# A change to a kernel

A Trainium2 kernel in raw Bass. Each change is traced through the code before it is run; then its result is given, and at the end why.

## The inputs

The reference program's inputs, by name, type and shape:

~~~text
x: float32 [4, 256, 256]
ctx_1024: float32 [4, 4096, 256]
mask_BxS2_bk0: bool [4, 4096]
L0_xattn_g1: float32 [256]
L0_xattn_b1: float32 [256]
L0_xattn_g2: float32 [256]
L0_xattn_b2: float32 [256]
L0_xattn_Wq: float32 [256, 1024]
L0_xattn_Wkv: float32 [256, 2048]
L0_xattn_Wout: float32 [1024, 256]
L0_attn_Wq: float32 [256, 256]
L0_attn_bq: float32 [256]
L0_attn_Wk: float32 [2, 256, 256]
L0_attn_bk: float32 [2, 256]
L0_attn_Wv: float32 [2, 256, 256]
L0_attn_bv: float32 [2, 256]
L0_attn_Wo: float32 [256, 256]
L0_attn_bo: float32 [256]
L0_attn_ln_g: float32 [256]
L0_attn_ln_b: float32 [256]
L0_ffn_Wqkv: float32 [6, 256, 3072]
L0_ffn_q_scale: float32 [6, 64]
L0_ffn_k_scale: float32 [6, 64]
L0_ffn_Wo: float32 [6, 1024, 256]
L0_ffn_ln_g: float32 [6, 256]
L0_ffn_ln_b: float32 [6, 256]
L0_ffn_W1: float32 [6, 256, 1364]
L0_ffn_b1: float32 [6, 1364]
L0_ffn_W2: float32 [6, 682, 256]
L0_ffn_b2: float32 [6, 256]
~~~

## The kernel

This version passes the check below. Parts that the changes do not touch are left out, as marked.

~~~python
from contextlib import ExitStack
import concourse.bass as bass
import numpy as np
from concourse import mybir
F32 = mybir.dt.float32
F32R = mybir.dt.float32r
I32 = mybir.dt.int32
U8 = mybir.dt.uint8
ALU = mybir.AluOpType
ACT = mybir.ActivationFunctionType
AX = mybir.AxisListType
P = 128
B, T, D = 4, 256, 256
S = 4096
H, DH = 16, 64
INNER = H * DH
PAIRS = H // 2
TT = T // P
KD = D // P
CHUNK = 256
CHUNKS = S // CHUNK
KT = CHUNK // P
GROUP = 4
LAYERS = 6
FF = int(D * 4 * 2 / 3)
FM = (FF + P - 1) // P
FWIDE = [min(P, FF - m * P) for m in range(FM)]
FAT = [sum(FWIDE[:m]) for m in range(FM)]
# ... lines 29 to 34 stand in the diff
HIGH, LOW = 0, 1
PARTS = ((HIGH, HIGH), (LOW, HIGH), (HIGH, LOW))
FAR = 3.0e38
BAND = 1.0e30
QK_SCALE = 8.0
C_LATE = 0
C_ID = C_LATE + 1
# ... lines 42 to 51 left out
V_FG, V_FB, V_B1A, V_B1G = 0, 2, 4, 4 + FM
KINDS = 4 + 2 * FM
ROWS = R_LAYER + KINDS * LAYERS
def constants():
# ... lines 56 to 69 left out
    scale = base[None, :] ** ((t - T // 2) / np.float32(WINDOW // 2))[:, None]
    scale = np.concatenate([scale, scale], -1).astype(np.float32)
    sign = np.where(np.arange(DH) < DH // 2, -1.0, 1.0).astype(np.float32)
    both = [(np.cos(freqs) * s, np.sin(freqs) * sign * s) for s in (-np.float32(QK_SCALE) * scale, 1.0 / scale)]
    for n, at in enumerate((C_COS, C_SIN)):
# ... lines 75 to 79 left out
class Chain:
    def __init__(self, eng, sem, base=0):
        self.eng, self.sem, self.base, self.n = eng, sem, base, 0
    def link(self, ins):
        self.n += 1
        ins.then_inc(self.sem, 1)
        self.eng.wait_ge(self.sem, self.base + self.n)
def hold(eng, sem):
    eng.sem_inc(sem, 1)
def begin_at(eng, count, sems):
    for sem in sems:
        eng.sem_inc(sem, count)
LINEAR_COUNTS = ("xn_ready", "xnT_full", "xnT_done", "q_full", "q_done", "kv_full", "kv_done",
                 "state_full", "state_done", "out_full", "yn_ready", "ynT_full", "ynT_done", "x_full", "x_done")
LAYER_COUNTS = ("w_high", "w_low", "xT_high", "vec_done", "tables_done", "xT_full", "xT_done", "qkv_full", "qkv_done", "square_done",
# ... lines 95 to 106 stand in the diff
        self.ident = self.const[:, C_ID:C_ID + P]
    def place_linear_weights(self):
        self.lin_place = ExitStack()
        self.wkv_in = self.sb("wkv_in", [P, KD, 2 * INNER], ctx=self.lin_place, side="right")
        self.lin_wq = self.wkv_in[:, 0, 0:KD * D].rearrange("p (k n) -> p k n", k=KD)
        self.lin_wkv = self.wkv_in[:, 1, 0:KD * 4 * D].rearrange("p (k s n c) -> p k s n c", k=KD, s=2, n=2)
        self.lin_wq_in, self.lin_wkv_in = self.sem("lin_wq_in"), self.sem("lin_wkv_in")
        self.lin_counts = [self.sem(f"lin_{n}") for n in LINEAR_COUNTS]
        self.wqk_in, self.wv_in, self.wo_in, self.w1_in, self.w2_in = (
            self.sem(n) for n in ("wqk_in", "wv_in", "wo_in", "w1_in", "w2_in"))
        self.layer_counts = [self.sem(f"loc_{n}") for n in LAYER_COUNTS]
    def load_linear_weights(self, eng):
        io = self.io
        eng.dma_start(self.lin_wq[:, :, :], io["attn_Wq"].rearrange("(k p) n -> p k n", p=P)).then_inc(self.lin_wq_in, 16)
        for s in range(2):
            for n, name in enumerate(("k", "v")):
# ... lines 123 to 136 stand in the diff
        io, one = self.io, bass.ds(i, 1)
        if which in ("qk", "v"):
            src = io["ffn_Wqkv"].rearrange("i (k p) n -> i p k n", p=P)
            at, wide, done = (0, INNER, self.wqk_in) if which == "qk" else (2 * INNER, INNER // 2, self.wv_in)
            for kk in range(KD):
                for j in range(2):
                    cut = slice(at + j * wide, at + (j + 1) * wide)
                    eng.dma_start(self.w_raw[:, kk, cut], src[one, :, kk, cut].rearrange("o p n -> (o p) n"))\
                        .then_inc(done, 16)
        elif which == "wo":
            src = io["ffn_Wo"].rearrange("i (k p) n -> i p k n", p=P)
            for j in range(4):
                eng.dma_start(self.wo[:, 2 * j:2 * j + 2, :], src[one, :, 2 * j:2 * j + 2, :].rearrange("o p k n -> (o p) k n"))\
                    .then_inc(self.wo_in, 16)
# ... lines 151 to 172 stand in the diff
        return ctx.enter_context(self.nc.psum_tensor(name, [P, 8, 512], F32))
    def sem(self, name):
        return self.ctx.enter_context(self.nc.semaphore(name))
def cross_attention(k):
    nc, io = k.nc, k.io
    k.place_linear_weights()
    U = 16
    RING = 4
    ON_ACT = 4
    with ExitStack() as ctx:
        sb = lambda name, shape, dt=F32: k.sb(name, shape, dt, ctx)
        with ExitStack() as shared:
            first = lambda name, shape, dt=F32: k.sb(name, shape, dt, shared)
# ... lines 186 to 204 left out
        bias = sb("bias", [P, CHUNK])
        xn = sb("xn", [P, KT, D])
# ... lines 207 to 231 left out
        ps = k.banks("ps_cross", ctx)
        PROJ, SCORE, TURN, OUT = 0, 2, 4, 6
        PAIR_SCORE, FIRST_SCORE = (SCORE, PROJ), (SCORE, OUT)
        VALUES, FIRST_VALUES = (PROJ, PROJ + 1, SCORE, SCORE + 1), (PROJ, PROJ + 1, PROJ, PROJ + 1)
        sem = k.sem
# ... lines 237 to 240 left out
        any_out, any_in, words_in, wkv_loaded, w_high, w_split = (
            sem(n) for n in ("any_out", "any_in", "words_in", "wkv_loaded", "w_high", "w_split"))
        ctx_in, chunk_mask_in, bias_done = sem("ctx_in"), sem("chunk_mask_in"), sem("bias_done")
        ln_var, ln_rstd, lat_ready, xn_ready = sem("ln_var"), sem("ln_rstd"), sem("lat_ready"), sem("xn_ready")
        lat_full, lat_high, lat_done = sem("lat_full"), sem("lat_high"), sem("lat_done")
        inT_full, inT_done, high_done, parts_done, inT_copied, q_full, q_done = sem("inT_full"), sem("inT_done"), sem("high_done"), sem("parts_done"), sem("inT_copied"), sem("q_full"), sem("q_done")
        k_full, k01_done, k_done, v_full, v_done = sem("k_full"), sem("k01_done"), sem("k_done"), sem("v_full"), sem("v_done")
        s_full, s_read, top_done, alpha_done = sem("s_full"), sem("s_read"), sem("top_done"), sem("alpha_done")
        p_ready, o_scaled, total_done = sem("p_ready"), sem("o_scaled"), sem("total_done")
        pT_full, pT_done, o_full, oT_done = sem("pT_full"), sem("pT_done"), sem("o_full"), sem("oT_done")
        back_full, back_done = sem("back_full"), sem("back_done")
        fin_ready, fin_full, fin_done = sem("fin_ready"), sem("fin_full"), sem("fin_done")
# ... lines 253 to 258 stand in the diff
            return eng.value_load(words[0:1, bass.ds(b, 1)], min_val=0, max_val=2 ** CHUNKS - 1)
        def chunks(eng, bits, body):
            with eng.Fori(0, CHUNKS // GROUP) as g:
                with eng.If((bits >> (g * GROUP)) & (2 ** GROUP - 1)):
                    with eng.Fori(0, GROUP) as n:
# ... lines 264 to 268 left out
        def _(sp):
# ... lines 270 to 290 left out
            for kind, src in sources:
                r, at = kind * LAYERS, shifted.get(kind, 0)
# ... lines 293 to 664 left out
            def norm(ch, src, dst, ln, tiles):
                for i, t in enumerate(tiles):
                    ins = dve.bn_stats(stats[:, i, :], src(t))
                ch.link(ins)
                hold(dve, dve_held)
                for i in range(len(tiles)):
                    ins = dve.bn_aggr(mv[:, i, :], stats[:, i, :])
                ch.link(ins)
                dve.tensor_scalar(var[:, 0:len(tiles)], mv[:, 0:len(tiles), 1], EPS, None, ALU.add).then_inc(ln_var, 1)
                dve.wait_ge(ln_rstd, ln + 1)
                return [dve.tensor_scalar(dst[:, t, :], src(t), mv[:, i, 0:1], rstd[:, i:i + 1], ALU.subtract, ALU.mult)
                        for i, t in enumerate(tiles)]
# ... lines 677 to 987 left out
def linear_parts(k, ps, y_out, sb):
    io = k.io
    U = 16
    C = D
    wq, wkv = k.lin_wq, k.lin_wkv
    wo = sb("lin_wo", [P, KD, C])
    bkv = sb("lin_bkv", [P, 2, 2, C])
    bo = sb("lin_bo", [P, C])
    xnT = sb("lin_xnT", [P, KD, T])
# ... lines 997 to 1008 left out
    KV, TURN, QUERY, STATE, OUT, X, TURN_Y = 2, 4, 4, 5, 6, 7, 7
    sem = k.sem
# ... lines 1011 to 1018 stand in the diff
                sp.dma_start(bkv[:, s, n, :], io[f"attn_b{name}"][s:s + 1, :].broadcast_to([P, C])).then_inc(bias_in, 16)
        sp.dma_start(bo[:, :], io["attn_bo"].rearrange("(o n) -> o n", o=1).broadcast_to([P, C])).then_inc(bias_in, 16)
        sp.dma_start(wo[:, :, :], io["attn_Wo"].rearrange("(k p) n -> p k n", p=P)).then_inc(wo_in, 16)
        for which in ("qk", "v", "wo", "w1"):
            k.load_layer_weights(sp, 0, which)
# ... lines 1024 to 1029 stand in the diff
                pe.wait_ge(xn_ready, 2 * U)
            pe.wait_ge(q_done, u)
# ... lines 1032 to 1036 left out
        def queries(u):
            pe.wait_ge(xnT_done, u + U)
# ... lines 1039 to 1110 left out
    def vector(dve):
        ch = Chain(dve, dve_step)
        xt = lambda b, t: k.x[:, b * TT + t, :]
# ... lines 1114 to 1154 left out
        def add_bias(b):
            both = k.x[:, b * TT:(b + 1) * TT, :]
# ... lines 1157 to 1160 left out
        def add_out(u, b):
            both = k.x[:, b * TT:(b + 1) * TT, :]
# ... lines 1163 to 1170 left out
    def gpsimd(pool):
# ... lines 1172 to 1175 left out
        def root(n, kind):
            pool.wait_ge(ln_var, n + 1)
            pool.tensor_tensor(rstd[:, kind, :], var[:, kind, :], half[:, :], ALU.pow).then_inc(ln_rstd, 1)
        return begin, root
    return sync, tensor, scalar, vector, gpsimd, (SUM_X, SUM_OUT, SUM_Y)
def local_layers(k):
    nc = k.nc
    k.place_layer_weights()
    U = 16
    LAYER = B * U
    SLOTS = 12
    RING = 6
# ... lines 1188 to 1194 stand in the diff
        vec = sb("vec", [P, KINDS])
        xT = sb("xT", [P, 2, KD, T], F32R)
        qk = sb("qk", [P, TT, 2 * INNER])
        v_even = sb("v_even", [P, TT, INNER])
        v_mid = sb("v_mid", [P, 2, INNER])
        work = sb("work", [P, 2, 2 * INNER])
# ... lines 1201 to 1206 left out
        zero = sb("zero_loc", [P, 1])
        top = sb("top_loc", [P, H, TT])
        total = sb("total_loc", [P, H, TT])
        late = sb("late", [P, B * TT, P])
# ... lines 1211 to 1214 left out
        ps = k.banks("ps_loc", ctx)
        y_out = k.layer_counts[-1]
        with ExitStack() as shared:
            linear = linear_parts(k, ps, y_out, lambda name, shape, dt=F32: k.sb(name, shape, dt, shared))
        linear_sync, linear_tensor, linear_scalar, linear_vector, linear_gpsimd, (SUM_X, SUM_OUT, SUM_Y) = linear
# ... lines 1220 to 1229 stand in the diff
        DENSE, WIDE_OUT, FFN_OUT, TURN, OUT = 0, 2, 3, 6, 7
        TURN_QK = (4, 5, 2, 3)
        FINISHED = [slice(0, (B - 1) * TT)] + [slice(t, t + 1) for t in range((B - 1) * TT, B * TT)]
# ... lines 1233 to 1238 stand in the diff
            bank, col = (2 if pair // 2 % 2 else 4) + e, (pair % 2) * T + t * P
            return bank, slice(col, col + P)
        sem = k.sem
        zeros_set = sem("zeros_set")
        (w_high, w_low, xT_high, vec_done, tables_done, xT_full, xT_done, qkv_full, qkv_done, square_done, norm2_done, floor_done,
# ... lines 1244 to 1255 stand in the diff
            return h + 1 if h < PIECES - 1 else LAYER
        block = ctx.enter_context(nc.Block())
        @block.sync
        def _(sp):
# ... lines 1260 to 1262 left out
            def shift(L, b):
                sp.wait_ge(y_mid, L + U * (b + 1))
                sp.dma_start(late[1:P, b * TT:(b + 1) * TT, :], k.y[0:P - 1, b * TT:(b + 1) * TT, P:D]).then_inc(late_in[b], 16)
                sp.dma_start(late[0:1, b * TT + 1, :], k.y[P - 1:P, b * TT, P:D]).then_inc(late_in[b], 16)
            def middle(L, b):
                sp.wait_ge(qkv_done, L + U * (b + 1))
                sp.dma_start(v_mid[0:WINDOW, b % 2, :], v[b % 2][WINDOW:P, 0, :]).then_inc(mid_in[b % 2], 16)
                sp.dma_start(v_mid[WINDOW:P, b % 2, :], v[b % 2][0:WINDOW, 1, :]).then_inc(mid_in[b % 2], 16)
# ... lines 1271 to 1276 stand in the diff
                middle(L, 1)
                shift(L, 0)
                if not first:
# ... lines 1280 to 1289 left out
                if not last:
                    middle(L + LAYER, 0)
# ... lines 1292 to 1307 stand in the diff
                pe.wait_ge(y_out, a + U)
                pe.wait_ge(qkv_done, a)
                for kk in range(KD):
                    for t in range(TT):
                        ins = pe.transpose(ps[:, DENSE + 1, kk * T + t * P:kk * T + (t + 1) * P],
                                           k.y[:, b * TT + t, kk * P:(kk + 1) * P], k.ident)
                ins.then_inc(xT_full, U)
            def project(a, b, j):
# ... lines 1316 to 1321 left out
                col = part * 512 if j < 8 else 2 * INNER + part * 512
# ... lines 1323 to 1374 left out
            def out(a, L, b, g):
# ... lines 1376 to 1380 left out
                for pair in (2 * g, 2 * g + 1):
                    at = (pair % 2) * T
                    for values, t, q0, q1 in ((v[b % 2][:, 0, :], 0, 0, P), (v_mid[:, b % 2, :], 1, 0, WINDOW),
                                              (v[b % 2][:, 1, :], 1, WINDOW, P)):
                        for i in range(2):
                            col = (2 * pair + i) * DH
# ... lines 1387 to 1399 left out
            def turn_xn(a, ahead):
                pe.wait_ge(xn_done, a + U)
                if ahead:
                    pe.wait_ge(qkv_done, a + 2 * U + SLOTS - 1)
                pe.wait_ge(u_done, a)
                for kk in range(KD):
                    for t in range(TT):
                        ins = pe.transpose(ps[:, DENSE, kk * T + t * P:kk * T + (t + 1) * P],
                                           xn[:, t, kk * P:(kk + 1) * P], k.ident)
                ins.then_inc(xnT_full, U)
# ... lines 1410 to 1417 stand in the diff
                    pe.wait_ge(u_done, a + m - 1)
                for part in range(2 if m < FM - 1 else 1):
# ... lines 1420 to 1427 stand in the diff
                    pe.wait_ge(w2_in, a + LAYER)
                pe.wait_ge(u_done, a + U)
                for t in range(TT):
                    for m in range(FM):
                        ins = pe.matmul(ps[:, FFN_OUT, t * D:(t + 1) * D], uT[:, m, t * P:(t + 1) * P], w2[:, m, :],
                                        start=m == 0, stop=m == FM - 1)
                    if before_last and t == 0:
                        shift_last(a + U)
                ins.then_inc(f2_full, U)
# ... lines 1437 to 1449 stand in the diff
                    if t == 0:
                        pe.wait_ge(y_out, a - U + LAYER + U)
# ... lines 1452 to 1458 stand in the diff
                n, nb = L + U * (b + 1), (b + 1) % B
                turn_qk(a, b == 0 and not ffn)
                scores(a, 0)
                if ahead:
# ... lines 1463 to 1590 left out
        def _(act):
# ... lines 1592 to 1604 left out
            def qkv_out(a, b, j):
# ... lines 1606 to 1611 left out
                dst = qk[:, t, part * 512:(part + 1) * 512] if j < 8 else v[b % 2][:, t, part * 512:(part + 1) * 512]
# ... lines 1613 to 1632 left out
            def probs_out(a, pair):
                act.wait_ge(o_full, a + 4 * (pair // 2))
                act.wait_ge(pT_full, a + 2 * pair + 2)
                act.activation(pT[:, pair % 2, :, :, :].rearrange("p i t q -> p (i t q)"), ps[:, TURN, :],
                               ACT.Copy).then_inc(pT_done, 2)
# ... lines 1638 to 1643 left out
            def xn_out(a, L, b):
                if b == 0:
                    act.wait_ge(vec_done, L + LAYER)
# ... lines 1647 to 1655 stand in the diff
                act.wait_ge(f_full, a + after(m, FM - 1))
                p0, col = (0, T) if m < FM - 1 else (DH, 0)
                act.activation(gate[0:n, m % 2, :], ps[p0:p0 + n, DENSE + m % 2, col:col + T], ACT.Gelu,
                               bias=vec[p0:p0 + n, V_B1G + m:V_B1G + m + 1]).then_inc(gate_done, 1 if m < FM - 1 else U - FM + 1)
            def slot(L, b, ffn, ahead, turn, split=False, late=False):
# ... lines 1661 to 1729 left out
                if split:
                    weights_high(L + LAYER, 6)
                    weights_high(L + LAYER, 7)
                    weights_high(L + LAYER, 8)
# ... lines 1734 to 1739 stand in the diff
                    weights_high(L + LAYER, 11)
            def layer(L, first, last):
                slot(L, 0, not first, True, True)
                slot(L, 1, True, True, True)
# ... lines 1744 to 1798 left out
        def _(dve):
# ... lines 1800 to 1806 left out
            def weights_low(L, h):
                dve.wait_ge(w_high, L + after_piece(h))
                kk, cols = piece(h)
                dve.tensor_tensor(wqkv[LOW][:, kk, cols], w_raw[:, kk, cols], wqkv[HIGH][:, kk, cols], ALU.subtract)\
                    .then_inc(w_low, 1 if h < PIECES - 1 else LAYER - PIECES + 1)
            def norms(a, t):
                at = a + 8 * t
# ... lines 1814 to 1819 left out
            def twists(a, L, t, half):
# ... lines 1821 to 1826 left out
                dst, src = (hi, lo) if half else (lo, hi)
# ... lines 1828 to 1830 left out
            def cosines_both(a, t):
                dve.wait_ge(twist_done, a + 8 * t + 8)
                dve.tensor_tensor(by_head(t), by_head(t), cos[:, t, :, :].unsqueeze(2).broadcast_to([P, 2, H, DH]), ALU.mult)\
                    .then_inc(cos_done, 8)
            def cosines(a, t, s):
                dve.wait_ge(twist_done, a + 8 * t + 8)
# ... lines 1837 to 1842 stand in the diff
                dve.tensor_tensor(qk[:, t, cols], qk[:, t, cols], work[:, 1, cols], ALU.add).then_inc(sum_done, 8)
            def scaled_keys(a, b, t):
                dve.wait_ge(rnorm_done, a + 8 * t + 8)
                dve.wait_ge(sum_done, a + 8 * t + 8)
# ... lines 1847 to 1858 left out
            def minima(a, b, pair):
# ... lines 1860 to 1866 left out
                for t in range(TT):
                    band = k.const[:, C_BAND0:C_BAND0 + P] if t == 0 else k.const[:, C_BAND1:C_BAND1 + P]
                    for e in range(2):
                        h = 2 * pair + e
                        bank, cols = score_at(pair, e, t)
                        ins = dve.tensor_tensor_reduce(
                            out=prob[:, 2 * (pair % RING) + e, t, :], in0=ps[:, bank, cols], in1=band,
                            scale=rnorm[:, b % 2, t, h:h + 1], scalar=FAR, op0=ALU.add, op1=ALU.min,
# ... lines 1875 to 1892 left out
            def add_attention(a, b):
                dve.wait_ge(y_full, a + U)
                both = k.y[:, b * TT:(b + 1) * TT, :]
                dve.tensor_tensor(both, ps[:, WIDE_OUT, :].rearrange("p (t c) -> p t c", t=TT), both, ALU.add).then_inc(y_mid, U)
            def halves(b, t, last):
                return (k.y[:, b * TT + t, 0:P], ps[:, TURN, t * P:(t + 1) * P] if last else late[:, b * TT + t, :])
# ... lines 1899 to 1905 stand in the diff
                    for n, part in enumerate(halves(b, t, last)):
# ... lines 1907 to 1914 left out
                dve.tensor_scalar(var[:, :], mv[:, :, 1], EPS, None, ALU.add).then_inc(ln_var, U)
            def normal(a, b, last=False):
                dve.wait_ge(xnT_full, a)
                dve.wait_ge(ln_rstd, a + U)
                for t in range(TT):
                    for n, part in enumerate(halves(b, t, last)):
# ... lines 1921 to 1926 stand in the diff
                    dve.wait_ge(f2_full, a)
                dve.wait_ge(gate_done, a + after(m, FM - 1))
                dve.scalar_tensor_tensor(out=uT[0:n, m, :], in0=ps[0:n, DENSE + m % 2, 0:T],
                                         scalar=vec[0:n, V_B1A + m:V_B1A + m + 1], in1=gate[0:n, m % 2, :],
                                         op0=ALU.add, op1=ALU.mult).then_inc(u_done, 1 if m < FM - 1 else U - FM + 1)
            def add_ffn(a, b):
                dve.wait_ge(b2_done, a + U)
                dve.wait_ge(f2_full, a + U)
                both = k.y[:, b * TT:(b + 1) * TT, :]
                dve.tensor_tensor(both, ps[:, FFN_OUT, :].rearrange("p (t c) -> p t c", t=TT), both, ALU.add).then_inc(y_out, U)
            def layer_vectors(L, i):
                dve.wait_ge(gate_done, L)
                dve.wait_ge(u_done, L)
                kinds = k.cols[:, R_LAYER:ROWS].rearrange("p (v i) -> p v i", i=LAYERS)
                dve.tensor_copy(vec[:, :], kinds[:, :, bass.ds(i, 1)].rearrange("p v o -> p (v o)")).then_inc(vec_done, LAYER)
# ... lines 1942 to 1948 stand in the diff
                nL = L if b < B - 1 else L + LAYER
                if late:
# ... lines 1951 to 1967 left out
                if first:
                    first_y(3, 8)
                minima(a, b, 2)
                inverse(a, 1)
# ... lines 1972 to 1977 stand in the diff
                inverse(a, 2)
# ... lines 1979 to 1990 left out
                if ahead:
                    cosines_both(n, 0)
                inverse(a, 4)
                minima(a, b, 7)
# ... lines 1995 to 2003 stand in the diff
                    x_low(L + U * (b + 2))
# ... lines 2005 to 2010 stand in the diff
                    gated(f, 0)
                o_out(a, 2)
                share(a, 7)
                if ffn:
# ... lines 2015 to 2039 left out
                if ahead:
                    scaled_keys(n, (b + 1) % B, 1)
# ... lines 2042 to 2054 stand in the diff
            keys_values_out(U, 0)
            keys_values_out(U, 1)
# ... lines 2057 to 2113 left out
            with dve.Fori(1, LAYERS - 1) as i:
                layer(dve.snap(i * LAYER + LAYER), i, dve.snap(i * 32 + 32), dve.snap(i * 32), False, False)
# ... lines 2116 to 2137 stand in the diff
            def weights_low(h):
                pool.wait_ge(w_high, LAYER + after_piece(h))
                kk, cols = piece(h)
                pool.tensor_tensor(wqkv[LOW][:, kk, cols], w_raw[:, kk, cols], wqkv[HIGH][:, kk, cols], ALU.subtract)\
                    .then_inc(w_low, 1 if h < PIECES - 1 else LAYER - PIECES + 1)
            def tables(L, i):
                pool.wait_ge(cos_done, L)
                pool.wait_ge(q_cos_done, L)
                scale = head_scale[:, bass.ds(i, 1), :, :].rearrange("p o s d -> p (o s) d")
# ... lines 2147 to 2153 left out
            def rotate(a, b, tiles=range(TT)):
                for t in tiles:
                    at = a + 8 * t
# ... lines 2157 to 2178 stand in the diff
            weights_low(0)
            lin_root(1, SUM_OUT)
# ... lines 2181 to 2198 left out
            lin_root(5, SUM_Y)
# ... lines 2200 to 2217 stand in the diff
        k = Kernel(nc, ctx, io)
# ... lines 2219 to 2223 left out
def prepare(nc, inputs):
    arrays, io = {}, {}
    def add(name, a):
        a = np.ascontiguousarray(a)
        arrays[f"in_{name}_dram"] = a
        io[name] = nc.dram_tensor(f"in_{name}_dram", a.shape, mybir.dt.from_np(a.dtype), kind="ExternalInput").ap()
    for name in _INS:
        add(name, inputs[name if name in ("x", "ctx_1024") else f"L0_{name}"])
    add("mask", np.asarray(inputs["mask_BxS2_bk0"]))
    add("const", constants())
    io["out"] = nc.dram_tensor("out_0_dram", (B, T, D), F32, kind="ExternalOutput").ap()
    return arrays, io
def kernel(**inputs):
# ... lines 2237 to 2239 left out
    arrays, io = prepare(nc, inputs)
# ... lines 2241 to 2243 left out
~~~

## The check

Each version is built for the chip and then run in the instruction-level simulator with its race detector on. The run must end, and the outputs must be finite and agree with the reference within bounds. A version can fail by a data race, a semaphore race, a deadlock, NaN or inf, wrong values, a read of memory that it has not written, or a refusal by the build. The simulator fills memory that was never written with NaN and refuses most reads of bytes that still belong to an earlier tile. The race detector takes semaphore waits and drains, with what follows from them, as order. Queue order serves between TensorE's matmuls and transposes, except in the row-tile case below; on another engine it does not order a compute instruction's write after an earlier compute instruction's read, whatever the distance. It also counts as data races, when nothing orders them, two engines on one PSUM bank and 32-partition quadrant, reads included; two matmuls from different row tiles of one tiling mode into one bank and quadrant; and two Pool instructions in which different Q7 cores both read or both write the same 16 partitions, the cores being counted from each operand's start partition. A wait on an engine's compute instruction covers its earlier compute instructions. Most reads of SBUF or PSUM bytes last written under another tensor's name are refused, padding included.

## Change 1, to the kernel above

~~~diff
--- before.py
+++ after.py
@@ -29,6 +29,8 @@
 REST = FWIDE[-1]
 GATE_REST = FF - REST + DH
 GATE_MAIN = GATE_REST + REST
+W1_WIDE = GATE_MAIN + FF - REST
+W1_CUT = W1_WIDE // 4 * 2
 WINDOW = 64
 LH, LD = 16, 16
 EPS = 1e-5
@@ -95,12 +97,13 @@
                 "norm2_done", "floor_done", "rnorm_done", "twist_done", "cos_done", "sum_done", "rope_done", "q_cos_done", "q_rope_done", "qk_full",
                 "q_done", "k_done", "s_full", "s_read", "exp_done", "rtotal_done", "p_done", "pT_full", "pT_done", "o_full",
                 "o_done", "y_full", "y_mid", "bn_done", "ln_stats", "ln_var", "ln_rstd", "xn_done", "xnT_full", "xnT_done",
-                "f_full", "gate_done", "u_done", "f2_full", "b2_done", "y_out")
+                "f_full", "gate_done", "u_done", "f2_full", "b2_done", "xn_wide", "w1_high", "w1_low", "y_out")
 class Kernel:
     def __init__(self, nc, ctx, io):
         self.nc, self.io = nc, io
         self.ctx = ctx
-        self.x = self.sb("x_all", [P, B * TT, D])
+        self.x_place = ExitStack()
+        self.x = self.sb("x_all", [P, B * TT, D], ctx=self.x_place, side="right")
         self.y = self.sb("y_all", [P, B * TT, D])
         self.const = self.sb("const", [P, C_ALL])
         self.cols = self.sb("cols", [P, ROWS])
@@ -123,14 +126,18 @@
                 eng.dma_start(self.lin_wkv[:, :, s, n, :], io[f"attn_W{name}"][s].rearrange("(k p) n -> p k n", p=P))\
                     .then_inc(self.lin_wkv_in, 16)
     def place_layer_weights(self):
+        with ExitStack() as shared:
+            self.x_back = self.sb("x_back", [P, B * TT, D], F32, shared)
         self.w_high = self.sb("w_high", [P, KD, 3 * INNER], F32R)
         with ExitStack() as shared:
             self.w_raw = self.sb("w_raw", [P, KD, 3 * INNER], F32, shared)
         self.w_low = self.sb("w_low", [P, KD, 3 * INNER], F32R)
         self.wo = self.sb("wo", [P, PAIRS, D])
-        self.w1 = self.sb("w1", [P, KD, GATE_MAIN + FF - REST])
+        with ExitStack() as shared:
+            self.w1_raw = self.sb("w1_raw", [P, KD, W1_WIDE], F32, shared)
+        self.w1_low = self.sb("w1_low", [P, KD, W1_WIDE], F32R)
         self.w2 = self.sb("w2", [P, FM, D])
-        self.b2 = self.sb("b2", [P, LAYERS, D])
+        self.b2 = self.sb("b2", [P, 1, D])
         self.head_scale = self.sb("head_scale", [P, LAYERS, 2, DH])
         self.b2_in, self.scale_in = self.sem("b2_in"), self.sem("scale_in")
     def load_layer_weights(self, eng, i, which):
@@ -151,22 +158,25 @@
         elif which == "w1":
             src = io["ffn_W1"].rearrange("i (k p) n -> i p k n", p=P)
             for kk in range(KD):
-                eng.dma_start(self.w1[:, kk, 0:FF], src[one, :, kk, 0:FF].rearrange("o p n -> (o p) n")).then_inc(self.w1_in, 16)
+                eng.dma_start(self.w1_raw[:, kk, 0:FF], src[one, :, kk, 0:FF].rearrange("o p n -> (o p) n")).then_inc(self.w1_in, 16)
             for at, cut in ((GATE_MAIN, slice(FF, 2 * FF - REST)), (GATE_REST, slice(2 * FF - REST, 2 * FF))):
-                eng.dma_start(self.w1[:, :, at:at + cut.stop - cut.start], src[one, :, :, cut].rearrange("o p k n -> (o p) k n"))\
+                eng.dma_start(self.w1_raw[:, :, at:at + cut.stop - cut.start], src[one, :, :, cut].rearrange("o p k n -> (o p) k n"))\
                     .then_inc(self.w1_in, 16)
         else:
             for m0, m1 in ((0, 2), (2, 4), (4, 5), (5, 6)):
                 src = io["ffn_W2"][one, FAT[m0]:FAT[m1 - 1] + FWIDE[m1 - 1], :]
                 eng.dma_start(self.w2[0:FWIDE[m0], m0:m1, :], src.rearrange("o (m p) n -> (o p) m n", p=FWIDE[m0]))\
                     .then_inc(self.w2_in, 16)
+    def load_layer_bias(self, eng, i):
+        src = self.io["ffn_b2"].rearrange("(o i) d -> i o d", o=1)[bass.ds(i, 1)]
+        for j in range(4):
+            cut = slice(j * D // 4, (j + 1) * D // 4)
+            eng.dma_start(self.b2[:, 0, cut], src[:, 0, cut].broadcast_to([P, D // 4])).then_inc(self.b2_in, 16)
     def load_layer_vectors(self, eng):
         io = self.io
         for n, name in enumerate(("q", "k")):
             src = io[f"ffn_{name}_scale"].rearrange("(o i) d -> o i d", o=1).broadcast_to([P, LAYERS, DH])
             eng.dma_start(self.head_scale[:, :, n, :], src).then_inc(self.scale_in, 16)
-        src = io["ffn_b2"].rearrange("(o i) d -> o i d", o=1).broadcast_to([P, LAYERS, D])
-        eng.dma_start(self.b2[:, :, :], src).then_inc(self.b2_in, 16)
     def sb(self, name, shape, dt=F32, ctx=None, side=None):
         return (ctx or self.ctx).enter_context(self.nc.sbuf_tensor(name, shape, dt, side=side))
     def banks(self, name, ctx):
@@ -253,6 +263,7 @@
         x_full, x_done = sem("x_full"), sem("x_done")
         dve_step, pool_step, sp_held, dve_held, pool_held, lats_done = (
             sem(f"cross_{n}") for n in ("dve_step", "pool_step", "sp_held", "dve_held", "pool_held", "lats_done"))
+        k.dve_held = dve_held
         ctx_dram = io["ctx_1024"].rearrange("b (c t p) d -> (b c) p t d", p=P, t=KT)
         mask_dram = io["mask"].rearrange("b (c n) -> (b c) n", n=CHUNK)
         def attended(eng, b, words=dense_word):
@@ -1011,8 +1022,8 @@
     wo_in, bias_in = sem("lin_wo_in"), sem("lin_bias_in")
     (xn_ready, xnT_full, xnT_done, q_full, q_done, kv_full, kv_done, st_full, st_done, out_full,
      yn_ready, ynT_full, ynT_done, x_full, x_done) = k.lin_counts
-    ln_var, ln_rstd, dve_step, half_set, dve_held = (
-        sem(f"lin_{n}") for n in ("ln_var", "ln_rstd", "dve_step", "half_set", "dve_held"))
+    ln_var, ln_rstd, dve_step, half_set = (sem(f"lin_{n}") for n in ("ln_var", "ln_rstd", "dve_step", "half_set"))
+    dve_held = k.dve_held
     def sync(sp):
         for s in range(2):
             for n, name in enumerate(("k", "v")):
@@ -1024,6 +1035,7 @@
         sp.wait_ge(half_set, 2)
         k.load_layer_weights(sp, 0, "w2")
         k.load_layer_vectors(sp)
+        k.load_layer_bias(sp, 0)
     def tensor(pe):
         def turn_xn(u, b):
             if b == B - 1:
@@ -1188,7 +1200,7 @@
     PIECES = 12
     with ExitStack() as ctx:
         sb = lambda name, shape, dt=F32: k.sb(name, shape, dt, ctx)
-        wqkv, w_raw, wo, w1, w2, b2, head_scale = (k.w_high, k.w_low), k.w_raw, k.wo, k.w1, k.w2, k.b2, k.head_scale
+        wqkv, w_raw, wo, w1_raw, w2, b2, head_scale = (k.w_high, k.w_low), k.w_raw, k.wo, k.w1_raw, k.w2, k.b2, k.head_scale
         wqk_in, wv_in, wo_in, w1_in, w2_in, b2_in, scale_in = k.wqk_in, k.wv_in, k.wo_in, k.w1_in, k.w2_in, k.b2_in, k.scale_in
         cos = sb("cos", [P, TT, 2, DH])
         sin = sb("sin", [P, TT, 2, DH])
@@ -1220,10 +1232,15 @@
         v = (v_even, sb("v_odd", [P, TT, INNER]))
         prob = sb("prob_loc", [P, 2 * RING, TT, P])
         pT = sb("pT", [P, 2, 2, TT, P])
-        xn = sb("xn_loc", [P, TT, D])
-        xnT = sb("xnT_loc", [P, KD, T])
-        gate = sb("gate", [P, 2, T])
+        w1 = (sb("w1_high", [P, KD, W1_WIDE], F32R), k.w1_low)
         k.lin_place.close()
+        k.x_place.close()
+        xn = k.sb("xn_loc", [P, TT, D], F32, ctx, "right")
+        with ExitStack() as shared:
+            xnT_wide = k.sb("xnT_wide", [P, KD, T], F32, shared, "right")
+        xnT_low = k.sb("xnT_low", [P, KD, T], F32R, ctx, "right")
+        xnT = (k.sb("xnT_high", [P, KD, T], F32R, ctx, "right"), xnT_low)
+        gate = k.sb("gate", [P, 2, T], F32, ctx, "right")
         qT = k.sb("qT_loc", [P, PAIRS, T], F32, ctx, "right")
         kT = k.sb("kT_loc", [P, PAIRS, T], F32, ctx, "right")
         oT, uT = qT, kT
@@ -1233,6 +1250,9 @@
         def piece(h):
             c, kk = divmod(h, KD)
             return kk, slice(c * 512, (c + 1) * 512)
+        def w1_piece(p):
+            kk, part = divmod(p, 2)
+            return kk, slice(part * W1_CUT, W1_WIDE if part else W1_CUT)
         def ring(pair):
             return slice(2 * (pair % RING), 2 * (pair % RING) + 2)
         def score_at(pair, e, t):
@@ -1244,12 +1264,12 @@
          rnorm_done, twist_done, cos_done, sum_done, rope_done, q_cos_done, q_rope_done, qk_full, q_done, k_done, s_full, s_read,
          exp_done, rtotal_done, p_done, pT_full, pT_done, o_full, o_done, y_full, y_mid, bn_done, ln_stats, ln_var,
          ln_rstd, xn_done, xnT_full, xnT_done, f_full, gate_done, u_done, f2_full, b2_done,
-         y_out) = k.layer_counts
-        dve_held, pe_held = sem("loc_dve_held"), sem("loc_pe_held")
+         xn_wide, w1_high_done, w1_low_done, y_out) = k.layer_counts
+        dve_held, pe_held = k.dve_held, sem("loc_pe_held")
         mid_in = [sem(f"mid_in{n}") for n in range(2)]
         late_in = [sem(f"late_in{b}") for b in range(B)]
         x_sum, out_done = sem("x_sum"), sem("out_done")
-        late_full, f2_half, x_mid, edge_set = sem("late_full"), sem("f2_half"), sem("x_mid"), sem("edge_set")
+        last_full, last_set = sem("last_full"), sem("last_set")
         def after(n, last):
             return n + 1 if n < last else U
         def after_piece(h):
@@ -1271,6 +1291,8 @@
             def ffn_weights(L, i):
                 sp.wait_ge(f_full, L)
                 k.load_layer_weights(sp, i, "w1")
+                sp.wait_ge(b2_done, L)
+                k.load_layer_bias(sp, i)
                 sp.wait_ge(f2_full, L)
                 k.load_layer_weights(sp, i, "w2")
             def layer(L, i, first, last):
@@ -1292,16 +1314,21 @@
                 if not last:
                     shift(L, 3)
                     k.load_layer_weights(sp, i + 1, "wo")
+            out = k.io["out"].rearrange("b (t p) c -> p (b t) c", p=P)
             middle(LAYER, 0)
+            sp.wait_ge(y_out, 2 * LAYER)
+            sp.dma_start(out, k.x[:, :, :]).then_inc(out_done, 16)
             layer(LAYER, 0, True, False)
             with sp.Fori(1, LAYERS - 1) as i:
                 layer(sp.snap(i * LAYER + LAYER), i, False, False)
             layer(LAYERS * LAYER, LAYERS - 1, False, True)
-            out = k.io["out"].rearrange("b (t p) c -> p (b t) c", p=P)
+            sp.wait_ge(qkv_done, (LAYERS + 1) * LAYER)
+            sp.wait_ge(out_done, 16)
+            sp.dma_start(k.x_back[:, :, :], out).then_inc(out_done, 16)
             for n, tiles in enumerate(FINISHED):
                 sp.wait_ge(x_sum, n + 1)
-                sp.dma_start(out[:, tiles, :], k.x[:, tiles, :]).then_inc(out_done, 16)
-            sp.wait_ge(out_done, 16 * len(FINISHED))
+                sp.dma_start(out[:, tiles, :], k.x_back[:, tiles, :]).then_inc(out_done, 16)
+            sp.wait_ge(out_done, 16 * (2 + len(FINISHED)))
         @block.tensor
         def _(pe):
             def turn_x(a, b):
@@ -1410,8 +1437,8 @@
             def widen(a, b, m, turn):
                 if m == 0:
                     if b == 0:
-                        pe.wait_ge(w1_in, a + LAYER)
-                    pe.wait_ge(xnT_done, a + U)
+                        pe.wait_ge(w1_low_done, a + LAYER)
+                    pe.wait_ge(xnT_done, a + U // 2)
                 if m == 1 and turn:
                     pe.wait_ge(xT_done, a + 4 * U)
                 if m >= 2:
@@ -1420,8 +1447,11 @@
                     col = part * GATE_MAIN + FAT[m]
                     n = P if m < FM - 1 else DH + REST
                     for kk in range(KD):
-                        ins = pe.matmul(ps[0:n, DENSE + m % 2, part * T:(part + 1) * T], w1[:, kk, col:col + n], xnT[:, kk, :],
-                                        start=kk == 0, stop=kk == KD - 1)
+                        if m == 0 and part == 0 and kk == 1:
+                            pe.wait_ge(xnT_done, a + U)
+                        for i, (pw, px) in enumerate(PARTS):
+                            ins = pe.matmul(ps[0:n, DENSE + m % 2, part * T:(part + 1) * T], w1[pw][:, kk, col:col + n],
+                                            xnT[px][:, kk, :], start=kk == 0 and i == 0, stop=kk == KD - 1 and i == 2)
                 ins.then_inc(f_full, 1 if m < FM - 1 else U - FM + 1)
             def narrow(a, b, before_last=False):
                 if b == 0:
@@ -1437,13 +1467,13 @@
             def shift_last(a):
                 pe.wait_ge(y_mid, a + U)
                 pe.wait_ge(pT_done, a + U)
-                pe.wait_ge(edge_set, 1)
+                pe.wait_ge(last_set, 1)
                 for t in range(TT):
                     parts = [(k.const[:, C_LATE:C_LATE + P], t)] + [(w_raw[:, 0, 0:P], t - 1)] * t
                     for n, (move, src) in enumerate(parts):
                         ins = pe.matmul(ps[:, TURN, t * P:(t + 1) * P], move, k.y[:, (B - 1) * TT + src, P:D],
                                         start=n == 0, stop=n == len(parts) - 1)
-                ins.then_inc(late_full, 1)
+                ins.then_inc(last_full, 1)
             def narrow_last(a):
                 pe.wait_ge(u_done, a + U)
                 for t, bank in enumerate((FFN_OUT, WIDE_OUT)):
@@ -1452,7 +1482,7 @@
                     for m in range(FM):
                         ins = pe.matmul(ps[:, bank, 0:D], uT[:, m, t * P:(t + 1) * P], w2[:, m, :],
                                         start=m == 0, stop=m == FM - 1)
-                    ins.then_inc(f2_half, 1)
+                    ins.then_inc(last_full, 1)
             def slot(L, b, ffn, ahead, turn):
                 a = L + U * b
                 f, fb = L + U * (b - 1), (b - 1) % B
@@ -1647,9 +1677,15 @@
                 act.wait_ge(f_full, a)
                 act.wait_ge(xnT_full, a + U)
                 for kk in range(KD):
-                    ins = act.activation(xnT[:, kk, :], ps[:, DENSE, kk * T:(kk + 1) * T], ACT.Identity,
-                                         bias=vec[:, V_FB + kk:V_FB + kk + 1], scale=vec[:, V_FG + kk:V_FG + kk + 1])
-                ins.then_inc(xnT_done, U)
+                    for dst in (xnT[HIGH], xnT_wide):
+                        ins = act.activation(dst[:, kk, :], ps[:, DENSE, kk * T:(kk + 1) * T], ACT.Identity,
+                                             bias=vec[:, V_FB + kk:V_FB + kk + 1], scale=vec[:, V_FG + kk:V_FG + kk + 1])
+                    ins.then_inc(xn_wide, U // 2)
+            def widening_high(L, p):
+                if p == 0:
+                    act.wait_ge(w1_in, L + LAYER)
+                kk, cols = w1_piece(p)
+                act.activation(w1[HIGH][:, kk, cols], w1_raw[:, kk, cols], ACT.Copy).then_inc(w1_high_done, LAYER // 4)
             def gates(a, m):
                 n = FWIDE[m]
                 act.wait_ge(u_done, a + max(m - 1, 0))
@@ -1734,6 +1770,9 @@
                 if ffn:
                     gates(f, 4)
                     gates(f, 5)
+                if b == 0:
+                    for p in range(4):
+                        widening_high(L, p)
                 if split:
                     weights_high(L + LAYER, 9)
                     weights_high(L + LAYER, 10)
@@ -1837,6 +1876,12 @@
                 part = by_head(t)[:, s]
                 dve.tensor_tensor(part, part, cos[:, t, s, :].unsqueeze(1).broadcast_to([P, H, DH]), ALU.mult)\
                     .then_inc(cos_done if s else q_cos_done, 8 if s else U)
+            def sums_early(a, t):
+                dve.wait_ge(cos_done, a + 8 * t + 8)
+                dve.tensor_tensor(qk[:, t, 0:INNER], qk[:, t, 0:INNER], work[:, 1, 0:INNER], ALU.add)
+            def sums_late(a, t):
+                dve.wait_ge(cos_done, a + 8 * t + 8)
+                dve.tensor_tensor(qk[:, t, INNER:], qk[:, t, INNER:], work[:, 1, INNER:], ALU.add).then_inc(sum_done, 8)
             def sums(a, t):
                 dve.wait_ge(cos_done, a + 8 * t + 8)
                 cols = slice(INNER if t == TT - 1 else 0, 2 * INNER)
@@ -1899,7 +1944,7 @@
             def moments(a, b, shifts, last=False):
                 dve.wait_ge(y_mid, a + U)
                 if last:
-                    dve.wait_ge(late_full, 1)
+                    dve.wait_ge(last_full, 1)
                 else:
                     dve.wait_ge(late_in[b], shifts)
                 for t in range(TT):
@@ -1921,6 +1966,16 @@
                         ins = dve.tensor_scalar(xn[:, t, n * P:(n + 1) * P], part, mv[:, t, 0:1], rstd[:, t:t + 1],
                                                 ALU.subtract, ALU.mult)
                 ins.then_inc(xn_done, U)
+            def xn_low(a):
+                for kk in range(KD):
+                    dve.wait_ge(xn_wide, a + U // 2 * (kk + 1))
+                    dve.tensor_tensor(xnT[LOW][:, kk, :], xnT_wide[:, kk, :], xnT[HIGH][:, kk, :], ALU.subtract)\
+                        .then_inc(xnT_done, U // 2)
+            def widening_low(L, p):
+                dve.wait_ge(w1_high_done, L + LAYER // 4 * (p + 1))
+                kk, cols = w1_piece(p)
+                dve.tensor_tensor(w1[LOW][:, kk, cols], w1_raw[:, kk, cols], w1[HIGH][:, kk, cols], ALU.subtract)\
+                    .then_inc(w1_low_done, LAYER // 4)
             def gated(a, m):
                 n = FWIDE[m]
                 if m == 0:
@@ -1942,7 +1997,7 @@
                 dve.wait_ge(vec_done, L + LAYER)
             (moments_x, normal_x, keys_values_out, states_out, moments_out, normal_out, add_bias, add_out, moments_y,
              first_y) = linear_vector(dve)
-            def slot(L, b, i, shifts, ffn, ahead, turn, split=False, late=False, first=False):
+            def slot(L, b, i, shifts, ffn, ahead, turn, split=False, late=False, first=False, kept=False):
                 a = L + U * b
                 f, fb = L + U * (b - 1), (b - 1) % B
                 n = L + U * (b + 1)
@@ -1972,6 +2027,8 @@
                 if late:
                     weights_low(L + LAYER, 10)
                     weights_low(L + LAYER, 11)
+                if kept:
+                    dve.wait_ge(out_done, 16)
                 if ffn:
                     normal(f, fb)
                 share(a, 1)
@@ -1995,9 +2052,11 @@
                 share(a, 4)
                 inverse(a, 5)
                 inverse(a, 6)
-                if ahead:
-                    sums(n, 0)
                 share(a, 5)
+                if ahead:
+                    sums_early(n, 0)
+                if ffn:
+                    xn_low(f)
                 if split:
                     weights_low(L + LAYER, 0)
                 if turn:
@@ -2005,6 +2064,8 @@
                 inverse(a, 7)
                 o_out(a, 1)
                 share(a, 6)
+                if ahead:
+                    sums_late(n, 0)
                 if split:
                     weights_low(L + LAYER, 1)
                 if ffn:
@@ -2042,13 +2103,16 @@
                 if split:
                     weights_low(L + LAYER, 6)
                 add_attention(a, b)
+                if b == 0:
+                    for p in range(4):
+                        widening_low(L, p)
                 if not ahead:
                     moments(a, b, None, last=True)
                 if ffn:
                     add_ffn(f, fb)
             def layer(L, i, shifts, last_shifts, first, last):
                 slot(L, 0, i, last_shifts, not first, True, True, first=first)
-                slot(L, 1, i, shifts, True, True, True)
+                slot(L, 1, i, shifts, True, True, True, kept=first)
                 slot(L, 2, i, shifts, True, True, not last, split=not last)
                 slot(L, 3, i, shifts, True, not last, not last, late=not last)
             moments_x(3)
@@ -2116,22 +2180,24 @@
             layer(LAYERS * LAYER, LAYERS - 1, LAYERS * 32, LAYERS * 32 - 32, False, True)
             f = LAYERS * LAYER + U * (B - 1)
             normal(f, B - 1, last=True)
+            xn_low(f)
             gated(f, 0)
+            dve.wait_ge(out_done, 32)
             dve.wait_ge(y_out, (LAYERS + 2) * LAYER - U)
-            dve.tensor_tensor(k.x[:, FINISHED[0], :], k.x[:, FINISHED[0], :], k.y[:, FINISHED[0], :], ALU.add).then_inc(x_sum, 1)
+            dve.tensor_tensor(k.x_back[:, FINISHED[0], :], k.x_back[:, FINISHED[0], :], k.y[:, FINISHED[0], :], ALU.add).then_inc(x_sum, 1)
             for m in range(1, FM):
                 gated(f, m)
-            dve.wait_ge(x_mid, 1)
+            dve.wait_ge(last_set, 2)
             for t, bank in enumerate((FFN_OUT, WIDE_OUT)):
-                dve.wait_ge(f2_half, t + 1)
-                xt = k.x[:, FINISHED[t + 1], :].rearrange("p o d -> p (o d)")
+                dve.wait_ge(last_full, t + 2)
+                xt = k.x_back[:, FINISHED[t + 1], :].rearrange("p o d -> p (o d)")
                 dve.tensor_tensor(xt, ps[:, bank, 0:D], xt, ALU.add).then_inc(x_sum, 1)
         @block.gpsimd
         def _(pool):
             lin_begin, lin_root = linear_gpsimd(pool)
             lin_begin()
             pool.memset(half[:, :], -0.5)
-            for buf in (zero[:, :], late[0:1, :, :], w1[:, :, FF:GATE_REST]):
+            for buf in (zero[:, :], late[0:1, :, :], w1_raw[:, :, FF:GATE_REST]):
                 ins = pool.memset(buf, 0.0)
             ins.then_inc(zeros_set, 1)
             pool.wait_ge(zeros_set, 1)
@@ -2157,22 +2223,24 @@
                     pool.wait_ge(floor_done, at + 8)
                     pool.wait_ge(s_read, a - U)
                     pool.tensor_tensor(rnorm[:, b % 2, t, :], norm2_floor[:, :], half[:, :], ALU.pow).then_inc(rnorm_done, 8)
-            def norm(a, i, b):
+            def norm(a, L, b):
                 pool.wait_ge(ln_var, a + U)
                 pool.tensor_tensor(rstd[:, :], var[:, :], half[:, 0:TT], ALU.pow).then_inc(ln_rstd, U)
                 pool.wait_ge(xn_done, a + U)
+                if b == 0:
+                    pool.wait_ge(b2_in, L)
                 both = k.y[:, b * TT:(b + 1) * TT, :]
-                pool.tensor_tensor(both, both, b2[:, bass.ds(i, 1), :].broadcast_to([P, TT, D]), ALU.add).then_inc(b2_done, U)
+                pool.tensor_tensor(both, both, b2[:, :, :].broadcast_to([P, TT, D]), ALU.add).then_inc(b2_done, U)
             def layer(L, i, last_i, first, last):
                 if not first:
-                    norm(L - U, last_i, B - 1)
+                    norm(L - U, L, B - 1)
                 rotate(L + U, 1)
                 for b in range(1, B - 1):
-                    norm(L + U * (b - 1), i, b - 1)
+                    norm(L + U * (b - 1), L, b - 1)
                     rotate(L + U * (b + 1), b + 1)
                 if not last:
                     tables(L + LAYER, i + 1)
-                norm(L + U * (B - 2), i, B - 2)
+                norm(L + U * (B - 2), L, B - 2)
                 if not last:
                     rotate(L + LAYER, 0)
             lin_root(0, SUM_X)
@@ -2200,18 +2268,18 @@
             lin_root(6, SUM_OUT)
             lin_root(7, SUM_Y)
             lin_root(8, SUM_Y)
-            pool.wait_ge(b2_in, 16)
             layer(LAYER, 0, 0, True, False)
             with pool.Fori(1, LAYERS - 1) as i:
                 layer(pool.snap(i * LAYER + LAYER), i, pool.snap(i - 1), False, False)
             layer(LAYERS * LAYER, LAYERS - 1, LAYERS - 2, False, True)
             pool.wait_ge(qkv_done, (LAYERS + 1) * LAYER)
             pool.memset(w_raw[:, 0, 1:P], 0.0)
-            pool.tensor_copy(w_raw[:, 0, 0:1], k.const[:, C_ID + P - 1:C_ID + P]).then_inc(edge_set, 1)
-            norm(LAYERS * LAYER + U * (B - 1), LAYERS - 1, B - 1)
+            pool.tensor_copy(w_raw[:, 0, 0:1], k.const[:, C_ID + P - 1:C_ID + P]).then_inc(last_set, 1)
+            norm(LAYERS * LAYER + U * (B - 1), LAYERS * LAYER, B - 1)
             pool.wait_ge(b2_done, (LAYERS + 1) * LAYER)
             last = slice((B - 1) * TT, B * TT)
-            pool.tensor_tensor(k.x[:, last, :], k.x[:, last, :], k.y[:, last, :], ALU.add).then_inc(x_mid, 1)
+            pool.wait_ge(out_done, 32)
+            pool.tensor_tensor(k.x_back[:, last, :], k.x_back[:, last, :], k.y[:, last, :], ALU.add).then_inc(last_set, 1)
 STAGES = (cross_attention, local_layers)
 def build(nc, io, stages=None):
     with ExitStack() as ctx:
~~~

### Trace

1. Hunks in order.
- Constants `W1_WIDE`, `W1_CUT`; new counts `xn_wide`, `w1_high`, `w1_low`.
- `x_all` moves to the right side under `x_place`; `x_back` shares bytes with `w_high`.
- `w1` becomes `w1_raw`, sharing bytes with `w1_low`, plus a separate `w1_high`. `b2` shrinks to one layer, loaded by `load_layer_bias`.
- `dve_held` is shared by the stages.
- `xn`, `xnT_wide`/`xnT_low`, `xnT_high` and `gate` move into the place of `x_all`.
- `late_full`/`f2_half` become `last_full`; `edge_set`/`x_mid` become `last_set`.
- sync: `x` is stored to `out`, reloaded into `x_back`, stored again at the end.
- tensor: `widen` runs three products over `PARTS`.
- scalar: two `xnT` writes, plus `widening_high`. vector: `xn_low`, `widening_low`, split `sums`, `kept` wait. gpsimd: `b2_in` wait per layer, memset of `w1_raw` padding, `x_back` sum.

2. Numbers: FF = int(682.67) = 682, FM = 6, FWIDE = five of 128 and 42, REST = 42, GATE_REST = 704, GATE_MAIN = 746, W1_WIDE = 746 + 640 = 1386, W1_CUT = 346 * 2 = 692. U = 16, LAYER = 64. The pieces are columns 0:692 and 692:1386 for each kk, four in all, each worth LAYER // 4 = 16.

3. Space. The left side loses `x_all` 8192, `xn`, `xnT`, `gate` 6144 and 5120 of `b2`, and gains `w1_high` 2 * 1386 * 4 = 11088. The right side gains `x_all` 8192. Net -176 bytes. In the second use of the right side, `xn` 2048 + `xnT_low` 2048 + `xnT_high` 2048 + `gate` 2048 = 8192, exactly `x_all`; `qT` and `kT` at 8192 each equal `wkv_in` at 16384. No refusal for space follows. Semaphores: three new counts plus `last_full`, `last_set`, against four removed and two `dve_held` dropped: one fewer.

4. Is `x` stored before its bytes become `xn`? The store waits `y_out` at 2 * LAYER = 128, reached after `first_y(3, 8)` in DVE's first slot. `xn` is first written by `normal(f, fb)` in slot 1, behind `if kept: dve.wait_ge(out_done, 16)`. ACT writes `xnT` and `gate` only after that through `xnT_full` and `f_full`. Does sync's wait starve slot 0? `middle(LAYER, 0)` precedes it, and `shift(L, 0)` needs `y_mid` from the end of the slot. No cycle shows.

5. `x_back` covers 8192 bytes of `w_high`, columns 0:2048 of kk = 0. The reload waits `qkv_done` at (LAYERS + 1) * LAYER, so every projection has read its weights, and `split=not last` means no further conversion. It also waits `out_done` 16, so the DRAM bytes are there. Consumers wait `out_done` 32, and later stores wait `x_sum`, hence the reload. `last_set` reaches 1 then 2, both from Pool; `last_full` reaches 1, 2, 3, all from PE. These close.

6. `b2`: four DMAs add 64 per layer. `norm` for b == 0 waits `b2_in >= L`: 64, then 128. The reload waits `b2_done, L`, past all four batches of the previous layer. Only the full total is waited for, which respects the Trainium skill's warning in "DMA: Bandwidth & Descriptors" about transfers sharing a semaphore. Closed.

7. `xnT`: ACT writes HIGH and wide for each kk and adds 8; `xn_low` waits a + 8 and a + 16 and adds 8 each; PE waits a + 8 before kk = 0 and a + 16 before kk = 1. The next write waits `f_full, a`, so PE has read the previous batch. `xnT_wide` and `xnT_low` share bytes; does ACT renew every byte of `xnT_wide` before DVE reads it again? Yes, `dst[:, kk, :]` writes all T columns of both kk.

8. `w1` ordering. First layer, L = 64: ACT waits `w1_in` 128, the same count PE used before; the pieces raise `w1_high_done` to 80, 96, 112, 128, and DVE waits exactly those. PE waits `w1_low_done` at 128 in slot 1; the four DVE writes come at the end of slot 0. For L = 128, `gates(f, 5)` has waited `f_full >= 128` before `widening_high`, so PE no longer reads `w1_high`. The DMA into `w1_raw` waits `f_full, L`, after the reads of `w1_low`. `widening_high` stands at the end of ACT's slot 0, so the loads behind `shift(L, 0)` are not held up by it on the printed lines.

9. Does `w1_raw` get the same full renewal as `xnT_wide`? The DMAs write 0:682 (`0:FF`), 746:1386 (`GATE_MAIN`, 640 wide) and 704:746 (`GATE_REST`, 42 wide). Columns 682:704 are never loaded. Their only printed write under this name is Pool's `for buf in (zero[:, :], late[0:1, :, :], w1_raw[:, :, FF:GATE_REST])`, once before the layers. The printed Pool `layer` has no memset.

10. In the first layer, ACT's piece 0 reads 0:692 and piece 1 reads 692:1386, padding included; the bytes still carry `w1_raw`'s name. Whether ACT has waited for `zeros_set` stands in lines left out. Then `widening_low` writes `w1[LOW][:, kk, cols]`, that is `k.w1_low`, on the same bytes, all 1386 columns. The padding now holds 0 - 0 = 0, written under `w1_low`.

11. Second layer, i = 1, the first trip of the Fori: the DMAs renew everything in `w1_raw` but columns 682:704. ACT then runs `act.activation(w1[HIGH][:, kk, cols], w1_raw[:, kk, cols], ACT.Copy)` with cols 0:692, which contains 682:692. Those bytes were last written as `w1_low`. The value would be a correct zero, but most reads of bytes last written under another tensor's name are refused, padding included. `w_raw`/`w_low` has no such gap: its loads cover 0:2048 in two cuts and 2048:3072 in two.

12. Remaining places: `sums_early` has no increment, but `sums_late` later on DVE adds 8 and a wait on it covers the earlier instruction. The three products open one PSUM group with `start` only at kk = 0, i = 0 and close at kk = 1, i = 2, so each group starts once. Nothing here fails earlier.

13. Weighing: ordering, counts and space hold on the printed lines. The padding of `w1_raw` is a certain fault on every schedule, met at the second layer's first `widening_high`. The forecast is a refused read of bytes that belong to another tensor.

Verdict before the run: it reads memory that it has not written, or goes out of bounds (chance of passing: 6 in 100).

### Result

The version failed with a data race.

~~~text
PsumBankConflict: PSUM bank conflict (core 0): PE WRITE(ps_loc) and the earlier Activation READ(ps_loc) both use PSUM bank 0, partitions 0-31, and nothing orders them: the earlier instruction is Activation instruction #992 and engine PE is only synchronized with Activation instructions through #990.
Prior Instruction I-13655 : ACT Activation out=[dt.float32@xnT_wide_set+256:[[512, 128], [1, 256]]] in=[dt.float32@ps_loc_set+256:[[4096, 128], [1, 256]], dt.float32@vec_set+3:[[16, 128], [1, 1]], dt.float32@vec_set+1:[[16, 128], [1, 1]], 0] func=ActivationFunctionType.Identity  update:S[loc_xn_wide]+=8
Current Instruction I-8793 :  PE Matmult wait:S[loc_xnT_done]>=72 out=[dt.float32@ps_loc_set:[[4096, 128], [1, 256]]] in=[dt.float32r@xnT_high_set:[[512, 128], [1, 256]], dt.float32r@w1_high_set:[[2772, 128], [1, 128]]] start_tensor_calc=True stop_tensor_calc=False tile_size=(128, 128) tile_position=(0, 0) 
~~~

## Trying a fix

`PE` writes bank 0 while Activation #992 (I-13655) still reads it, PE knowing Activation only through #990. `xn_out` reads `ps[:, DENSE, kk * T:(kk + 1) * T]` twice per `kk`; the read at +256 is `kk` = 1 into `xnT_wide`. With a = 64, `widen` waits `xnT_done` >= 72, the changed `a + U // 2`, which proves only the `kk` = 0 reads. Its matmul then overwrites the same bank. PE must await both halves; `xnT_done` at `a + U` proves all four reads and both operands, in one wait. Step 9's padding is mended too: columns 682:704 become `w1_low` in layer one and are never reloaded as `w1_raw`, so later conversions must skip them, keeping both matmul operands' zeros.

~~~diff
--- before.py
+++ after.py
@@ -31,5 +31,4 @@
 GATE_MAIN = GATE_REST + REST
 W1_WIDE = GATE_MAIN + FF - REST
-W1_CUT = W1_WIDE // 4 * 2
 WINDOW = 64
 LH, LD = 16, 16
@@ -1251,7 +1250,7 @@
             c, kk = divmod(h, KD)
             return kk, slice(c * 512, (c + 1) * 512)
-        def w1_piece(p):
+        def w1_piece(p, again):
             kk, part = divmod(p, 2)
-            return kk, slice(part * W1_CUT, W1_WIDE if part else W1_CUT)
+            return kk, slice(GATE_REST, W1_WIDE) if part else slice(0, FF if again else GATE_REST)
         def ring(pair):
             return slice(2 * (pair % RING), 2 * (pair % RING) + 2)
@@ -1439,5 +1438,5 @@
                     if b == 0:
                         pe.wait_ge(w1_low_done, a + LAYER)
-                    pe.wait_ge(xnT_done, a + U // 2)
+                    pe.wait_ge(xnT_done, a + U)
                 if m == 1 and turn:
                     pe.wait_ge(xT_done, a + 4 * U)
@@ -1448,6 +1447,4 @@
                     n = P if m < FM - 1 else DH + REST
                     for kk in range(KD):
-                        if m == 0 and part == 0 and kk == 1:
-                            pe.wait_ge(xnT_done, a + U)
                         for i, (pw, px) in enumerate(PARTS):
                             ins = pe.matmul(ps[0:n, DENSE + m % 2, part * T:(part + 1) * T], w1[pw][:, kk, col:col + n],
@@ -1682,8 +1679,8 @@
                                              bias=vec[:, V_FB + kk:V_FB + kk + 1], scale=vec[:, V_FG + kk:V_FG + kk + 1])
                     ins.then_inc(xn_wide, U // 2)
-            def widening_high(L, p):
+            def widening_high(L, p, again):
                 if p == 0:
                     act.wait_ge(w1_in, L + LAYER)
-                kk, cols = w1_piece(p)
+                kk, cols = w1_piece(p, again)
                 act.activation(w1[HIGH][:, kk, cols], w1_raw[:, kk, cols], ACT.Copy).then_inc(w1_high_done, LAYER // 4)
             def gates(a, m):
@@ -1773,5 +1770,5 @@
                 if b == 0:
                     for p in range(4):
-                        widening_high(L, p)
+                        widening_high(L, p, ffn)
                 if split:
                     weights_high(L + LAYER, 9)
@@ -1972,7 +1969,7 @@
                     dve.tensor_tensor(xnT[LOW][:, kk, :], xnT_wide[:, kk, :], xnT[HIGH][:, kk, :], ALU.subtract)\
                         .then_inc(xnT_done, U // 2)
-            def widening_low(L, p):
+            def widening_low(L, p, again):
                 dve.wait_ge(w1_high_done, L + LAYER // 4 * (p + 1))
-                kk, cols = w1_piece(p)
+                kk, cols = w1_piece(p, again)
                 dve.tensor_tensor(w1[LOW][:, kk, cols], w1_raw[:, kk, cols], w1[HIGH][:, kk, cols], ALU.subtract)\
                     .then_inc(w1_low_done, LAYER // 4)
@@ -2106,5 +2103,5 @@
                 if b == 0:
                     for p in range(4):
-                        widening_low(L, p)
+                        widening_low(L, p, ffn)
                 if not ahead:
                     moments(a, b, None, last=True)
~~~

PE's first write to the bank now follows DVE's second `xn_low`, which follows ACT's last read; neither waits on that matmul, so no cycle appears. In slot 0 `ffn` is false only in the first layer, where 0:704 is converted; later layers convert 0:682 and 704:1386. No count or space total changes. The remaining risk is a fault in the later layers or the `x_back` tail that the first stop hid, or a left-out ordering of the first padding read. Chance of passing: 77 in 100.

The patched version passed the check.

The run confirms the order in bank 0 and that no later fault stops the patched version, which was not run on a chip. The race is cured with more order than needed: the `kk` = 0 products now also wait for DVE's second `xn_low`, so the change's overlap there is given up, where, by the printed lines, a wait for `xn_wide` at `a + U` beside the change's own two waits would do. The padding hunks had no run of their own.

## Why change 1 failed

The rule that decides the case is the check's: two engines on one PSUM bank and 32-partition quadrant need an order, reads included, whatever the columns. ACT's pending reads lie in columns 256:512 and PE's first write in 0:256, which does not help.

Before the change, `pe.wait_ge(xnT_done, a + U)` protected these lines, because ACT's last activation in `xn_out` raised that count.

The padding falls under a second rule of the check: most reads of bytes last written under another tensor's name are refused, padding included. No run showed that refusal.

A chip would be exposed to the race too. The Trainium skill's PSUM page gives TensorE writes against ScalarE reads in one bank and quadrant, disjoint columns included, as `PSUM_COLLISION`, and says that colliding reads mostly return wrong data. On a chip this kernel was not run.

The trace in hindsight. Step 7 went wrong. It quoted the waits "a + 8 before kk = 0 and a + 16 before kk = 1" and checked only the SBUF operands. It assumed that a count sufficient for the matmul's inputs also frees its output bank, though `turn_xn`, `xn_out` and `widen` all print `DENSE` as the bank. Step 12's "Nothing here fails earlier" was therefore false, and so was step 13's claim that ordering holds.

The padding fault of steps 9 to 11 lies in the second layer, and the failing run stopped in the first, so that refusal was not run. By the check's rule its reasoning stands. The patched version does not have it: `w1_piece` includes columns 682:704 only while `again` is false, which is the first layer.

To carry over. When one full wait is split so that a matmul can start on the first half of its operands, check that what the engine has waited for by then still covers every other engine's earlier reads and writes in the PSUM bank and 32-partition quadrants the matmul writes, whatever the columns.
